# A change to a kernel

A Trainium2 kernel in raw Bass. Each change is traced through the code before it is run; then its result is given, and at the end why.

## The inputs

From the reference program:

~~~python
kernel_name = 'mk_cond_resid_d4_seqx_r8_0f8b9c'
~~~

The reference program's inputs, by name, type and shape:

~~~text
x: float32 [8, 128, 512]
itok_B_0_23: int32 [8]
itok_B_0_15: int32 [8]
itok_B_3_7: int32 [8]
itok_Bx16_0_63: int32 [8, 16]
itok_B_207_1644: int32 [8]
L0_cond_W: float32 [512, 512]
L0_cond_b: float32 [512]
L0_cond_lora_As: float32 [32, 512, 16]
L0_cond_lora_Bs: float32 [32, 16, 512]
L1_cond_weight: float32 [16, 512, 512]
L2_cond_A: float32 [8, 512, 16]
L2_cond_B: float32 [8, 16, 512]
L3_cond_Wq: float32 [4096, 512]
L3_cond_Wk: float32 [1024, 512]
L3_cond_Wv: float32 [1024, 512]
L3_cond_Wo: float32 [512, 4096]
L3_cond_q_norm_w: float32 [128]
L3_cond_k_norm_w: float32 [128]
L3_cond_k_cache: float32 [64, 32, 8, 128]
L3_cond_v_cache: float32 [64, 32, 8, 128]
~~~

## The kernel

This version passes the check below. Parts that the changes do not touch are left out, as marked.

~~~python
from contextlib import ExitStack
import numpy as np
import concourse.bass as bass
from concourse import mybir
ALU = mybir.AluOpType
ACT = mybir.ActivationFunctionType
F32 = mybir.dt.float32
F32R = mybir.dt.float32r
I32 = mybir.dt.int32
P = 128
B = 8
HID = 512
KT = HID // P
RANK = 16
SLOTS0, SLOTS1, SLOTS2 = 32, 16, 8
HQ, HK, D = 32, 8, 128
GROUP = HQ // HK
PAGES, PSIZE, NPP = 64, 32, 16
CACHE = NPP * PSIZE
CCH = CACHE // P
CH = CCH + 1
KEYS = CACHE + P
ROWS_PER_PAGE = PSIZE // CCH
UNITS = HK * B
WQKV = GROUP * D + 2 * D
WCOLS = KT * WQKV + GROUP * HID
WCH = WCOLS // B
AHEAD = B + 1
THETA = 10000.0
EPS = 1e-06
SCALE = 1.0 / float(np.sqrt(D))
LORA_SCALE = 2.0
NEG = -1e30
TWO_PI = 2.0 * np.pi
TURN_A = 6.28125
TURN_B = float(np.float32(np.round((TWO_PI - TURN_A) * 2.0**21) / 2.0**21))
TURN_C = float(TWO_PI - TURN_A - TURN_B)
ROUND_MAGIC = 1.5 * 2.0**23
PI_BELOW = float(np.nextafter(np.float32(np.pi), np.float32(0.0)))
def build(nc, x, x_t, ids0, ids1, ids2, table, lens, w0_t, bias0, lora_a, lora_b, w1_t, w2_b, w2_a,
          w_qkvo, q_norm, k_norm, k_rows, v_rows, inv_freq, row_in_table, ident_in, out):
    ctx = ExitStack()
    with ctx:
        def sem(name):
            return ctx.enter_context(nc.semaphore(name))
        def sb(name, shape, dt=F32, scope=ctx):
            return scope.enter_context(nc.sbuf_tensor(name, shape, dt))
        def pb(name, shape, scope=ctx):
            return scope.enter_context(nc.psum_tensor(name, shape, F32))
# ... lines 50 to 55 left out
        cos_k = sb("cos_k", [P, B, D])
        sin_k = sb("sin_k", [P, B, D])
# ... lines 58 to 66 left out
        xt_dram = nc.dram_tensor("xt_split", [B, P, 2, HID], F32).ap()
# ... lines 68 to 72 left out
        def w_home(chunk):
            return ((chunk >> 3) & 1) * WCOLS + (chunk & 7) * WCH
        w_hi_flat = w_hi[:, :, :].rearrange("p s c -> p (s c)")
        w_lo_flat = w_lo[:, :, :].rearrange("p s c -> p (s c)")
        def weight_high(copy, chunk, raw):
            return copy(w_hi_flat[:, bass.ds(w_home(chunk), WCH)], raw)
        def weight_low(chunk, raw):
            hi = w_hi_flat[:, bass.ds(w_home(chunk), WCH)]
            lo = w_lo_flat[:, bass.ds(w_home(chunk), WCH)]
            return nc.gpsimd.tensor_tensor(lo, raw, hi.bitcast(F32), ALU.subtract)
        with ExitStack() as p1:
            def slot(s):
                return s % 2
            def turns_of_slot(i, s):
                return i + s // 2 + 1
# ... lines 88 to 92 left out
            xbt = sb("xbt", [P, 2, HID], scope=p1)
# ... lines 94 to 115 left out
            wk_row = sb("wk_row", [P, D], scope=p1)
            wq_signed = sb("wq_signed", [P, D], scope=p1)
            wk_signed = sb("wk_signed", [P, D], scope=p1)
            row_f = sb("row_f", [P, B], scope=p1)
            sin_t = sb("sin_t", [P, B, D // 2], scope=p1)
# ... lines 121 to 132 left out
            def psem(name):
                return ctx.enter_context(nc.semaphore(name))
# ... lines 135 to 137 left out
                [psem(f"{name}_{which}") for which in ("even", "odd")] for name in ("x_in", "xt_in", "ab0_in", "w1_in", "ab2_in"))
            ones_set = psem("ones_set")
            w0_hi_out, w0_lo_out = psem("w0_hi_out"), psem("w0_lo_out")
            xt_hi_out, xt_lo_out = psem("xt_hi_out"), psem("xt_lo_out")
            base_done, h0_done, h0_out, l0_done, x1_out = (psem(s) for s in ("base_done", "h0_done", "h0_out", "l0_done", "x1_out"))
            t1_done, t1_out, l1_done, x2_out = (psem(s) for s in ("t1_done", "t1_out", "l1_done", "x2_out"))
            t2_done, t2_out, h2_done, h2_out = (psem(s) for s in ("t2_done", "t2_out", "h2_done", "h2_out"))
            l2_done, x3_out, y_out, t3_done = (psem(s) for s in ("l2_done", "x3_out", "y_out", "t3_done"))
            t3_hi, t3_lo, xt_stored = (psem(s) for s in ("t3_hi", "t3_lo", "xt_stored"))
            tab8_set, pool_step, arg_set, trig_done = (psem(s) for s in ("tab8_set", "pool_step", "arg_set", "trig_done"))
            w_first_in = [psem(f"w_first_in_{which}") for which in ("even", "odd")]
            def one(t, at):
                return t[bass.ds(at, 1)].rearrange("a p k r -> p (a k) r") if len(t.shape) == 4 else t[bass.ds(at, 1)].rearrange("a p c -> (a p) c")
        with ExitStack() as p2:
            kt_hi = sb("kt_hi", [P, KEYS], F32R, scope=p2)
            kt_lo = sb("kt_lo", [P, KEYS], F32R, scope=p2)
            v_hi = sb("v_hi", [P, CH, D], F32R, scope=p2)
            v_lo = sb("v_lo", [P, CH, D], F32R, scope=p2)
            qt_hi = sb("qt_hi", [P, GROUP * P], F32R, scope=p2)
            qt_lo = sb("qt_lo", [P, GROUP * P], F32R, scope=p2)
            prob = sb("prob", [P, GROUP, KEYS], scope=p2)
            pt_hi = sb("pt_hi", [P, CH, GROUP * P], F32R, scope=p2)
            pt_lo = sb("pt_lo", [P, CH, GROUP * P], F32R, scope=p2)
            ot_hi = sb("ot_hi", [P, GROUP * P], F32R, scope=p2)
            ot_lo = sb("ot_lo", [P, GROUP * P], F32R, scope=p2)
            rot_a = sb("rot_a", [P, GROUP + 1, D], scope=p2)
            rot_b = sb("rot_b", [P, GROUP + 1, D], scope=p2)
            rot = sb("rot", [P, GROUP + 1, D], scope=p2)
            key_sum = sb("key_sum", [P, D], scope=p2)
            mask = sb("mask", [P, KEYS], scope=p2)
            junk = sb("junk", [P, GROUP + 1, D], scope=p2)
            sq = sb("sq", [P, GROUP + 1], scope=p2)
            var = sb("var", [P, GROUP + 1], scope=p2)
            rstd = sb("rstd", [P, GROUP + 1], scope=p2)
            q_gain = sb("q_gain", [P, GROUP], scope=p2)
            low = sb("low", [P, GROUP], scope=p2)
            total = sb("total", [P, GROUP], scope=p2)
            inv = sb("inv", [P, GROUP], scope=p2)
            ps_s = pb("ps_s", [P, 3 * 512], p2)
            ps_ring = pb("ps_ring", [P, 2, 512], p2)
            ps_q = pb("ps_q", [P, 512], p2)
            ps_kv = pb("ps_kv", [P, 512], p2)
            ps_o = pb("ps_o", [P, 512], p2)
            def psem(name):
                return ctx.enter_context(nc.semaphore(name))
# ... lines 183 to 193 left out
            pv_done, ot_hi_out, ot_lo_out = psem("pv_done"), psem("ot_hi_out"), psem("ot_lo_out")
            out_proj, y_added, out_in = psem("out_proj"), psem("y_added"), psem("out_in")
            MIDDLE = KEYS - (512 - P)
            CUTS = ((KEYS - MIDDLE, KEYS), (0, KEYS - MIDDLE)), ((0, MIDDLE), (MIDDLE, KEYS))
            def score_slot(h):
                return P + (h % 2) * KEYS
            with nc.Block() as block:
                @block.sync
                def _(sp):
                    def first_input(i, s, first=False, start=False):
                        e, at = 2 * i + s, slot(s)
                        if not first:
                            sp.wait_ge(l0_done, e - 1)
                            sp.nop(nofuse=True)
                        if not start:
                            sp.dma_start(xbt[:, at, :], one(x_t, e)).then_inc(xt_in[at], 16)
                        id0 = sp.value_load(ids[0:1, 0, bass.ds(e, 1)], min_val=0, max_val=SLOTS0 - 1)
                        sp.dma_start(a0[:, at, :, :], one(lora_a, id0)).then_inc(ab0_in[at], 16)
                        sp.dma_start(b0[0:RANK, at, :], one(lora_b, id0)).then_inc(ab0_in[at], 16)
                        if not first:
                            sp.wait_ge(x1_out, e - 1)
                            sp.nop(nofuse=True)
                        sp.dma_start(xb[:, at, :], one(x, e)).then_inc(x_in[at], 16)
                    def second_weights(i, s, first=False):
                        e, at = 2 * i + s, slot(s)
# ... lines 219 to 221 left out
                        id1 = sp.value_load(ids[0:1, 1, bass.ds(e, 1)], min_val=0, max_val=SLOTS1 - 1)
                        sp.dma_start(w1[:, at, :, :], one(w1_t, id1)).then_inc(w1_in[at], 16)
                    def third_adapter(i, s, first=False):
                        e, at = 2 * i + s, slot(s)
                        if not first:
                            sp.wait_ge(l2_done, e - 1)
                            sp.nop(nofuse=True)
                        id2 = sp.value_load(ids[0:1, 2, bass.ds(e, 1)], min_val=0, max_val=SLOTS2 - 1)
                        sp.dma_start(b2[:, at, :, :], one(w2_b, id2)).then_inc(ab2_in[at], 16)
                        sp.dma_start(a2[:, at, :], one(w2_a, id2)).then_inc(ab2_in[at], 16)
                    sp.dma_start(xbt[:, 0, :], one(x_t, 0)).then_inc(xt_in[0], 16)
                    for k in range(KT):
                        sp.dma_start(w0_raw[:, k, :], w0_t[:, k, :]).then_inc(w0_in[k], 16)
                    sp.wait_ge(ids_in, 16)
                    first_input(0, 0, first=True, start=True)
                    for at in (0, 1):
                        sp.dma_start(b0[RANK:RANK + 1, at, :], bias0).then_inc(bias_in, 16)
                    sp.dma_start(ids[:, 1, :], ids1).then_inc(other_ids_in, 16)
                    sp.dma_start(ids[:, 2, :], ids2).then_inc(other_ids_in, 16)
                    sp.dma_start(ident[:, :], ident_in).then_inc(ident_in_place, 16)
                    sp.wait_ge(other_ids_in, 32)
                    second_weights(0, 0, first=True)
                    first_input(0, 1, first=True)
                    def layers(i, s, input_next=True, weights_next=True, first=False, start=False):
                        if input_next:
                            first_input(i, s + 2)
                        if weights_next:
                            second_weights(i, s + 1, first=start)
                        third_adapter(i, s, first=first)
# ... lines 251 to 259 left out
                    def step(n, weights, last, finished):
                        if not last:
                            sp.wait_ge(kv_proj, n + 1)
                            sp.nop(nofuse=True)
                            sp.dma_start(x_s[:, :, :].bitcast(F32), xt_dram[bass.ds((n + 1) & 7, 1), :, :, :].rearrange("a p s c -> p (a s) c")).then_inc(x_s_in, 16)
                        if weights:
                            sp.wait_ge(w_split, n + AHEAD)
                            sp.dma_start(w_raw[:, 0, :], w_qkvo[bass.ds(n + AHEAD, 1), :, :].rearrange("a p c -> p (a c)")).then_inc(w_raw_in, 16)
                        if finished:
                            sp.wait_ge(y_added, n)
                            sp.nop(nofuse=True)
                            sp.dma_start(out[bass.ds((n - 1) & 7, 1), :, :].rearrange("a p c -> p (a c)"),
                                         y[:, bass.ds((n - 1) & 7, 1), :].rearrange("p a c -> p (a c)")).then_inc(out_in, 16)
# ... lines 273 to 283 left out
                def _(pool):
                    steps = [0]
                    def step(ins):
                        steps[0] += 1
                        ins.then_inc(pool_step, 1)
                        pool.wait_ge(pool_step, steps[0])
                    nc.gpsimd.iota(pos[:, :], [[1, CCH], [CCH, P]], base=0, channel_multiplier=0,
                                   allow_small_or_imprecise_dtypes=True)
# ... lines 292 to 296 left out
                    pool.dma_start(wq_row[:, :], q_norm.partition_broadcast(P)).then_inc(tables_in, 16)
                    pool.dma_start(wk_row[:, :], k_norm.partition_broadcast(P)).then_inc(tables_in, 16)
                    step(nc.gpsimd.iota(row_f[:, :], [[0, B]], base=0, channel_multiplier=1,
                                        allow_small_or_imprecise_dtypes=True))
# ... lines 301 to 326 left out
                    def load_chunk(j, at):
                        pool.dma_start(w_raw[:, at, :], one(w_qkvo, 2 * j + at)).then_inc(w_first_in[at], 16)
# ... lines 329 to 348 left out
                    def gather(row, raw, rows, arrived):
                        pool.nop(nofuse=True)
                        nc.gpsimd.indirect_dma_start(
                            raw[:, :], None, rows, bass.IndirectOffsetOnAxis(row[:, 0:1], axis=0)).then_inc(arrived, 16)
# ... lines 353 to 358 left out
                    def next_keys(u):
                        pool.wait_ge(kc_turned, u)
                        next_rows(u)
                        gather(row_s, k_raw, k_rows, k_in)
                    def sum_queries(u, first=False):
                        pool.wait_ge(q_rotated, u + 1)
                        if not first:
                            pool.wait_ge(rot_turned, u)
                        nc.gpsimd.tensor_tensor(rot[:, 0:GROUP, :], rot_a[:, 0:GROUP, :], rot_b[:, 0:GROUP, :], ALU.add).then_inc(q_summed, 1)
                    def norm_factors(u):
                        pool.wait_ge(var_done, u + 1)
                        nc.gpsimd.tensor_tensor(rstd[:, :], var[:, :], neg_half[:, :], ALU.pow).then_inc(rstd_done, 1)
                    def step(n, weights, last, first=False):
                        vl = v_lo[:, 0:CCH, :].rearrange("p c d -> p (c d)")
                        vh = v_hi[:, 0:CCH, :].rearrange("p c d -> p (c d)")
                        pool.wait_ge(v_hi_out, n + 1)
                        nc.gpsimd.tensor_tensor(vl, v_raw[:, :], vh.bitcast(F32), ALU.subtract).then_inc(v_split, 1)
                        if not last:
                            pool.wait_ge(v_split, n + 1)
                            gather(row_s, v_raw, v_rows, v_in)
                        if weights:
                            pool.wait_ge(w_rounded, n + AHEAD + 1)
                            weight_low(n + AHEAD, w_raw[:, 0, :]).then_inc(w_split, 1)
                        if not last:
                            sum_queries(n + 1)
                            norm_factors(n + 1)
# ... lines 385 to 396 left out
                def _(act):
                    def copy(dst, src):
                        return nc.scalar.activation(dst, src, ACT.Copy)
                    act.dma_start(ids[:, 0, :], ids0).then_inc(ids_in, 16)
                    def input_high(i, s, first=False):
                        act.wait_ge(xt_in[slot(s)], 16 * turns_of_slot(i, s))
                        if not first:
                            act.wait_ge(base_done, 2 * i + s)
                        copy(xbt_hi[:, :], xbt[:, slot(s), :]).then_inc(xt_hi_out, 1)
                    def lora_high(e, first=False):
                        act.wait_ge(h0_done, e + 1)
                        if not first:
                            act.wait_ge(l0_done, e)
                        nc.scalar.activation(h0[0:RANK, :], ps_h0[0:RANK, 0:P], ACT.Copy, scale=LORA_SCALE).then_inc(h0_out, 1)
# ... lines 411 to 415 left out
                    def second_turned(e, first=False):
                        act.wait_ge(t2_done, e + 1)
                        if not first:
                            act.wait_ge(h2_done, e)
                        copy(x2t[:, :], ps_t2[:, :]).then_inc(t2_out, 1)
                    def second_low_rank(e, first=False):
                        act.wait_ge(h2_done, e + 1)
                        if not first:
                            act.wait_ge(l2_done, e)
                        copy(h2[:, :], ps_h2[0:RANK, 0:P]).then_inc(h2_out, 1)
                    def third_turned(e, first=False):
                        act.wait_ge(t3_done, e + 1)
                        if not first:
                            act.wait_ge(xt_stored, 16 * e)
                        copy(x3t[:, 0, :], ps_t3[:, :]).then_inc(t3_hi, 1)
                    def store(e):
                        act.wait_ge(t3_lo, e + 1)
                        act.dma_start(one(xt_dram, e), x3t[:, :, :].bitcast(F32)).then_inc(xt_stored, 16)
                    def layers(i, s, t2=True, t1=True, stored=True, h0_next=True, input_next=True, first=False, second=False):
                        t = 2 * i + s
                        if t2:
                            second_turned(t - 1, first=second)
                        if t1:
                            first_turned(t, first=first)
                        if stored:
                            store(t - 2)
                        if t2:
                            second_low_rank(t - 1, first=second)
                        if h0_next:
                            lora_high(t + 1)
                        if input_next:
                            input_high(i, s + 2)
                        if t2:
                            third_turned(t - 1, first=second)
# ... lines 450 to 457 left out
                    with act.Fori(1, B // 2 - 1) as i:
                        layers(i, 0)
                        layers(i, 1)
                    act.wait_ge(arg_set, 1)
                    nc.scalar.activation(sin_t[:, :, :], sin_arg, ACT.Sin)
                    nc.scalar.activation(cos_t[:, :, :], cos_arg, ACT.Sin).then_inc(trig_done, 1)
                    layers(B // 2 - 1, 0, input_next=False)
                    layers(B // 2 - 1, 1, h0_next=False, input_next=False)
                    nc.scalar.activation(exp_warm[:, :], ident[:, 0:1], ACT.Exp)
                    def copy(dst, src):
                        return nc.scalar.activation(dst, src, ACT.Copy)
                    def square(src, h):
                        nc.scalar.activation(junk[:, h, :], src, ACT.Square, accum_out=sq[:, h:h + 1]).then_inc(sq_done, 1)
                    def query_squares(u, heads, first=False):
                        act.wait_ge(q_rotated, u + 1)
                        if not first:
                            act.wait_ge(var_done, u)
                        for h in heads:
                            square(ps_q[:, h * D:(h + 1) * D], h)
                    def key_squares(u):
                        act.wait_ge(kv_proj, u + 1)
                        square(ps_kv[:, 0:D], GROUP)
                    def scale_key(u):
                        act.wait_ge(key_summed, u + 1)
                        act.wait_ge(rstd_done, u + 1)
                        nc.scalar.activation(rot[:, GROUP, :], key_sum[:, :], ACT.Copy, scale=rstd[:, GROUP:GROUP + 1]).then_inc(key_scaled, 1)
                    def cached_high(u, first=False):
                        act.wait_ge(kc_turned, u + 1)
                        if not first:
                            act.wait_ge(scores, GROUP * u)
                        copy(kt_hi[:, 0:CACHE], ps_ring[:, 0, :]).then_inc(kc_hi_out, 1)
                    def rotated_high(u):
                        act.wait_ge(rot_turned, u + 1)
                        copy(qt_hi[:, :], ps_q[:, :])
                        copy(kt_hi[:, CACHE:KEYS], ps_kv[:, 2 * D:3 * D]).then_inc(qt_hi_out, 1)
                    def out_high(u):
                        act.wait_ge(pv_done, u + 1)
                        copy(ot_hi[:, :], ps_o[:, :]).then_inc(ot_hi_out, 1)
                    def exps(n, h):
                        act.wait_ge(low_done, GROUP * n + h + 1)
                        nc.scalar.activation(prob[:, h, :], prob[:, h, :], ACT.Exp, bias=low[:, h:h + 1], scale=-1.0,
                                             accum_out=total[:, h:h + 1]).then_inc(exp_done, 1)
                    def normalize(n, h):
                        act.wait_ge(inv_done, GROUP * n + h + 1)
                        nc.scalar.activation(prob[:, h, :], prob[:, h, :], ACT.Copy, scale=inv[:, h:h + 1]).then_inc(prob_done, 1)
                    def chunk_high(n, c, bank):
                        act.wait_ge(p_turned, CH * n + c + 1)
                        copy(pt_hi[:, c, :], ps_ring[:, bank, :]).then_inc(pt_hi_out, 1)
                    def step(n, last, first=False):
                        if not first:
                            out_high(n - 1)
                        exps(n, 0)
                        exps(n, 1)
                        act.wait_ge(kv_proj, n + 1)
                        copy(v_hi[:, CCH, :], ps_kv[:, D:2 * D]).then_inc(vn_hi_out, 1)
                        normalize(n, 0)
                        normalize(n, 1)
                        if not last:
                            cached_high(n + 1)
                        exps(n, 2)
                        exps(n, 3)
                        normalize(n, 2)
                        normalize(n, 3)
                        if not last:
                            query_squares(n + 1, (0, 1))
                        chunk_high(n, 0, 1)
                        chunk_high(n, 1, 0)
                        if not last:
                            query_squares(n + 1, (2, 3))
                            key_squares(n + 1)
                        chunk_high(n, 2, 1)
                        if not last:
                            scale_key(n + 1)
                        chunk_high(n, 3, 0)
                        chunk_high(n, 4, 1)
                        if not last:
                            rotated_high(n + 1)
                    second_turned(B - 1)
                    store(B - 2)
                    second_low_rank(B - 1)
                    query_squares(0, range(GROUP), first=True)
                    key_squares(0)
                    third_turned(B - 1)
                    store(B - 1)
                    scale_key(0)
                    cached_high(0, first=True)
                    rotated_high(0)
                    step(0, False, first=True)
                    with act.Fori(1, UNITS - 1) as n:
                        step(n, False)
                    step(UNITS - 1, True)
                    out_high(UNITS - 1)
                @block.tensor
                def _(pe):
                    def turn(dst, src, done):
                        for k in range(KT):
                            mm = nc.tensor.transpose(dst[:, k * P:(k + 1) * P], src[:, k * P:(k + 1) * P], ident[:, :])
                        mm.then_inc(done, 1)
# ... lines 556 to 575 left out
                    def lora_out(e, at):
                        pe.wait_ge(h0_out, e + 1)
                        nc.tensor.matmul(ps_l0[:, :], h0[:, :], b0[:, at, :], start=False, stop=True).then_inc(l0_done, 1)
# ... lines 579 to 586 left out
                    def layer_2_in(i, s):
                        at = slot(s)
                        pe.wait_ge(t2_out, 2 * i + s + 1)
                        pe.wait_ge(ab2_in[at], 32 * turns_of_slot(i, s))
                        for k in range(KT):
                            mm = nc.tensor.matmul(ps_h2[0:RANK, 0:P], b2[:, at, k, :], x2t[:, k * P:(k + 1) * P],
                                                  start=(k == 0), stop=(k == KT - 1))
                        mm.then_inc(h2_done, 1)
                    def layer_2_out(e, at):
                        pe.wait_ge(h2_out, e + 1)
                        nc.tensor.matmul(ps_l2[:, :], h2[:, :], a2[:, at, :], start=True, stop=True).then_inc(l2_done, 1)
                    def layers(i, s, l0=True, l1=True, l2=True, second=False):
                        t = 2 * i + s
                        if l2:
                            pe.wait_ge(x2_out, t)
                            turn(ps_t2, x2[:, slot(s - 1), :], t2_done)
                        if l1:
                            pe.wait_ge(x1_out, t + 1)
                            turn(ps_t1, x1[:, slot(s), :], t1_done)
                        if l0:
                            base(t + 1)
                        if l2:
                            layer_2_in(i, s - 1)
                        if l0:
                            lora_in(i, s + 1)
                        if l1:
                            layer_1(i, s)
                        if l2:
                            layer_2_out(t - 1, slot(s - 1))
                        if l0:
                            lora_out(t + 1, slot(s + 1))
                        if l2:
                            pe.wait_ge(x3_out, t)
                            if not second:
                                pe.wait_ge(t3_lo, t - 1)
                            turn(ps_t3, x3, t3_done)
# ... lines 623 to 635 left out
                    def weight_rows(unit, at, size):
                        home = ((unit >> 3) & 1) * WCOLS + at
                        return w_hi_flat[:, bass.ds(home, size)], w_lo_flat[:, bass.ds(home, size)]
# ... lines 639 to 643 left out
                    def project_queries(u, first=False):
                        pe.wait_ge(x_s_in, 16 * (u + 1))
                        if not first:
                            pe.wait_ge(w_split, ((u >> 3) << 3) + B)
                            pe.wait_ge(qt_lo_out, u)
                        project(ps_q[:, :], u, 0, GROUP * D, (0, 1))
                    def project_queries_rest(u):
                        project(ps_q[:, :], u, 0, GROUP * D, (2, 3)).then_inc(q_proj, 1)
                    def project_new_key(u, first=False):
                        if not first:
                            pe.wait_ge(vn_lo_out, u)
                        project(ps_kv[:, 0:2 * D], u, GROUP * D, 2 * D, (0,))
                    def project_new_key_rest(u):
                        project(ps_kv[:, 0:2 * D], u, GROUP * D, 2 * D, (1, 2, 3)).then_inc(kv_proj, 1)
                    def turn_cached(u):
                        pe.wait_ge(k_in, 16 * (u + 1))
                        for c in range(CCH):
                            mm = nc.tensor.transpose(ps_ring[:, 0, c * P:(c + 1) * P], k_raw[:, c * D:(c + 1) * D], ident[:, :])
                        mm.then_inc(kc_turned, 1)
                    def turn_rotated(u):
                        pe.wait_ge(q_summed, u + 1)
                        pe.wait_ge(key_scaled, u + 1)
                        for h in range(GROUP):
                            nc.tensor.transpose(ps_q[:, h * P:(h + 1) * P], rot[:, h, :], ident[:, :])
                        nc.tensor.transpose(ps_kv[:, 2 * D:3 * D], rot[:, GROUP, :], ident[:, :]).then_inc(rot_turned, 1)
                    def score_pair(n, pair):
                        pe.wait_ge(low_done, GROUP * n + 2 * pair)
# ... lines 671 to 692 left out
                    def values(n, c):
                        pe.wait_ge(pt_lo_out, CH * n + c + 1)
                        mm = three(ps_o[:, :], (v_hi[:, c, :], v_lo[:, c, :]), (pt_hi[:, c, :], pt_lo[:, c, :]),
                                   c == 0, c == CH - 1)
                        if c == CH - 1:
                            mm.then_inc(pv_done, 1)
                    def step(n, last, first=False):
                        pe.wait_ge(qt_lo_out, n + 1)
                        pe.wait_ge(kc_lo_out, n + 1)
                        score_pair(n, 0)
                        if not last:
                            project_queries(n + 1)
                            turn_cached(n + 1)
                        score_pair(n, 1)
                        if not last:
                            project_queries_rest(n + 1)
                        if not first:
                            put_out(n - 1)
                        if not last:
                            project_new_key(n + 1)
                        turn_probs(n, 0, 1)
                        pe.wait_ge(kc_lo_out, n + 1 if last else n + 2)
                        turn_probs(n, 1, 0)
                        if not last:
                            project_new_key_rest(n + 1)
                        pe.wait_ge(v_split, n + 1)
                        pe.wait_ge(vn_lo_out, n + 1)
                        if not first:
                            pe.wait_ge(y_added, n)
                        pe.wait_ge(pt_lo_out, CH * n + 1)
                        turn_probs(n, 2, 1)
                        values(n, 0)
                        pe.wait_ge(pt_lo_out, CH * n + 2)
                        turn_probs(n, 3, 0)
                        values(n, 1)
                        pe.wait_ge(pt_lo_out, CH * n + 3)
                        turn_probs(n, 4, 1)
                        if not last:
                            turn_rotated(n + 1)
                        values(n, 2)
                        values(n, 3)
                        values(n, 4)
                    pe.wait_ge(w_split, B)
                    pe.wait_ge(x2_out, B)
                    turn(ps_t2, x2[:, slot(B - 1), :], t2_done)
                    project_queries(0, first=True)
                    layer_2_in(B // 2 - 1, 1)
                    project_queries_rest(0)
                    layer_2_out(B - 1, slot(B - 1))
                    project_new_key(0, first=True)
                    project_new_key_rest(0)
                    pe.wait_ge(x3_out, B)
                    pe.wait_ge(t3_lo, B - 1)
                    turn(ps_t3, x3, t3_done)
                    turn_cached(0)
                    turn_rotated(0)
                    step(0, False, first=True)
                    with pe.Fori(1, UNITS - 1) as n:
                        step(n, False)
                    step(UNITS - 1, True)
                    put_out(UNITS - 1)
                @block.vector
                def _(dve):
                    def rest(dst, src, high):
                        return nc.vector.tensor_tensor(dst, src, high.bitcast(F32), ALU.subtract)
                    def input_low(i, s):
                        dve.wait_ge(xt_hi_out, 2 * i + s + 1)
                        rest(xbt_lo[:, :], xbt[:, slot(s), :], xbt_hi[:, :]).then_inc(xt_lo_out, 1)
                    def third_turned(e):
                        dve.wait_ge(t3_hi, e + 1)
                        rest(x3t[:, 1, :], ps_t3[:, :], x3t[:, 0, :]).then_inc(t3_lo, 1)
                    def first_sum(i, s):
                        dve.wait_ge(l0_done, 2 * i + s + 1)
                        dve.wait_ge(x_in[slot(s)], 16 * turns_of_slot(i, s))
                        nc.vector.tensor_tensor(x1[:, slot(s), :], ps_l0[:, :], xb[:, slot(s), :], ALU.add).then_inc(x1_out, 1)
                    def second_sum(e, at):
                        dve.wait_ge(l1_done, e + 1)
                        nc.vector.tensor_tensor(x2[:, at, :], ps_l1[:, :], x1[:, at, :], ALU.add).then_inc(x2_out, 1)
                    def third_sum(e, at, first=False):
                        dve.wait_ge(l2_done, e + 1)
                        if not first:
                            dve.wait_ge(y_out, e)
                        nc.vector.tensor_tensor(x3[:, :], ps_l2[:, :], x2[:, at, :], ALU.add).then_inc(x3_out, 1)
                    def keep_sum(e):
                        dve.wait_ge(x3_out, e + 1)
                        nc.vector.tensor_copy(y[:, bass.ds(e, 1), :].rearrange("p a c -> p (a c)"), x3[:, :]).then_inc(y_out, 1)
                    def rotary_tables(w, signed, cs, sn):
                        half = D // 2
                        def wide(w, cut):
                            return w[:, cut].rearrange("p (b d) -> p b d", b=1).broadcast_to([P, B, half])
                        for here, there in ((slice(0, half), slice(half, D)), (slice(half, D), slice(0, half))):
                            nc.vector.tensor_tensor(cs[:, :, here], cos_t[:, :, :], wide(w, here), ALU.mult)
                            nc.vector.tensor_tensor(sn[:, :, here], sin_t[:, :, :], wide(signed, there), ALU.mult)
                    def layers(i, s, l0=True, l1=True, l2=True, input_next=True, second=False):
                        t = 2 * i + s
                        if input_next:
                            input_low(i, s + 2)
                        if l1:
                            second_sum(t, slot(s))
                        if l2:
                            dve.wait_ge(x2_out, t)
                            third_sum(t - 1, slot(s - 1), first=second)
                        if l0:
                            dve.wait_ge(x2_out, t)
                            first_sum(i, s + 1)
                        if l2:
                            keep_sum(t - 1)
                        if l2:
                            third_turned(t - 1)
                    nc.vector.memset(h0[:, :], 1.0).then_inc(ones_set, 1)
                    input_low(0, 0)
                    for k in range(KT):
                        dve.wait_ge(w0_hi_out, k + 1)
                        rest(w0_lo[:, k, :], w0_raw[:, k, :], w0_hi[:, k, :]).then_inc(w0_lo_out, 1)
                    input_low(0, 1)
                    first_sum(0, 0)
                    dve.wait_ge(tables_in, 16 * 6)
                    nc.vector.tensor_scalar(tab8[:, :], tab_i[:, :], float(ROWS_PER_PAGE), None, ALU.mult).then_inc(tab8_set, 1)
                    dve.wait_ge(tab8_set, 1)
                    nc.vector.tensor_tensor(
                        row_id[:, :].rearrange("p (g b) -> p g b", g=HK), part_row[:, :].rearrange("p (g b) -> p g b", g=HK),
                        tab8[:, :].rearrange("p (g b) -> p g b", g=1).broadcast_to([P, HK, B]), ALU.add).then_inc(row_id_set, 1)
                    layers(0, 0, l2=False)
                    layers(0, 1, second=True)
                    with dve.Fori(1, B // 2 - 1) as i:
                        layers(i, 0)
                        layers(i, 1)
                    layers(B // 2 - 1, 0, input_next=False)
                    dve.wait_ge(trig_done, 1)
                    rotary_tables(wq_row, wq_signed, cos_q, sin_q)
                    layers(B // 2 - 1, 1, l0=False, input_next=False)
                    rotary_tables(wk_row, wk_signed, cos_k, sin_k)
                    def rest(dst, src, high):
                        return nc.vector.tensor_tensor(dst, src, high.bitcast(F32), ALU.subtract)
                    def set_mask(u):
                        nc.vector.tensor_scalar(mask[:, 0:CACHE], pos[:, :], len_f[:, bass.ds(u & 7, 1)], NEG,
                                                ALU.is_ge, ALU.mult).then_inc(mask_set, 1)
                    def swap(src, heads):
                        return src.rearrange("p (h s d) -> p h s d", h=heads, s=2)
                    def halves(u, table, heads):
                        for o in (0, D // 2):
                            yield slice(o, o + D // 2), slice(D // 2 - o, D - o), table[:, bass.ds(u & 7, 1), o:o + D // 2].broadcast_to([P, heads, D // 2])
                    def rotate_queries(u, first=False):
                        dve.wait_ge(q_proj, u + 1)
                        if not first:
                            dve.wait_ge(q_summed, u)
                        q = ps_q[:, :].rearrange("p (h d) -> p h d", h=GROUP)
                        nc.vector.tensor_tensor(rot_a[:, 0:GROUP, :], q, cos_q[:, bass.ds(u & 7, 1), :].broadcast_to([P, GROUP, D]), ALU.mult)
                    def rotate_queries_rest(u):
                        q = ps_q[:, :].rearrange("p (h d) -> p h d", h=GROUP)
                        for here, there, sines in halves(u, sin_q, GROUP):
                            ins = nc.vector.tensor_tensor(rot_b[:, 0:GROUP, here], q[:, :, there], sines, ALU.mult)
                        ins.then_inc(q_rotated, 1)
                    def variances(u, first=False):
                        dve.wait_ge(sq_done, (GROUP + 1) * (u + 1))
                        if not first:
                            dve.wait_ge(rstd_done, u)
                        nc.vector.tensor_scalar(var[:, :], sq[:, :], 1.0 / D, EPS, ALU.mult, ALU.add).then_inc(var_done, 1)
                    def rotate_key(u, first=False):
                        if not first:
                            dve.wait_ge(key_scaled, u)
                        key = ps_kv[:, 0:D].rearrange("p (h d) -> p h d", h=1)
                        nc.vector.tensor_tensor(rot_a[:, GROUP:, :], key, cos_k[:, bass.ds(u & 7, 1), :], ALU.mult)
                        for here, there, sines in halves(u, sin_k, 1):
                            ins = nc.vector.tensor_tensor(rot_b[:, GROUP:, here], key[:, :, there], sines, ALU.mult)
                        ins.then_inc(key_rotated, 1)
                        dve.wait_ge(key_rotated, u + 1)
                        nc.vector.tensor_tensor(key_sum[:, :], rot_a[:, GROUP, :], rot_b[:, GROUP, :], ALU.add).then_inc(key_summed, 1)
                    def gains(u, first=False):
                        dve.wait_ge(rstd_done, u + 1)
                        nc.vector.tensor_scalar(q_gain[:, :], rstd[:, 0:GROUP], -SCALE, None, ALU.mult).then_inc(gain_done, 1)
                    def values_high(n, first=False):
                        dve.wait_ge(v_in, 16 * (n + 1))
                        if not first:
                            dve.wait_ge(pv_done, n)
                        nc.vector.tensor_copy(v_hi[:, 0:CCH, :].rearrange("p c d -> p (c d)"), v_raw[:, :]).then_inc(v_hi_out, 1)
                    def weights_high(n):
                        dve.wait_ge(w_raw_in, 16 * (n + 1))
                        weight_high(nc.vector.tensor_copy, n + AHEAD, w_raw[:, 0, :]).then_inc(w_rounded, 1)
                    def cached_low(u):
                        dve.wait_ge(kc_hi_out, u + 1)
                        rest(kt_lo[:, 0:CACHE], ps_ring[:, 0, :], kt_hi[:, 0:CACHE]).then_inc(kc_lo_out, 1)
                    def rotated_low(u):
                        dve.wait_ge(qt_hi_out, u + 1)
                        rest(qt_lo[:, :], ps_q[:, :], qt_hi[:, :])
                        rest(kt_lo[:, CACHE:KEYS], ps_kv[:, 2 * D:3 * D], kt_hi[:, CACHE:KEYS]).then_inc(qt_lo_out, 1)
                    def out_low(u):
                        dve.wait_ge(ot_hi_out, u + 1)
                        rest(ot_lo[:, :], ps_o[:, :], ot_hi[:, :]).then_inc(ot_lo_out, 1)
# ... lines 882 to 887 left out
                    def inverse(n, h):
                        dve.wait_ge(exp_done, GROUP * n + h + 1)
                        nc.vector.reciprocal(inv[:, h:h + 1], total[:, h:h + 1]).then_inc(inv_done, 1)
                    def add_out(u):
                        dve.wait_ge(out_proj, u + 1)
                        yb = y[:, bass.ds(u & 7, 1), :].rearrange("p a c -> p (a c)")
                        nc.vector.tensor_tensor(yb, ps_o[:, :], yb, ALU.add).then_inc(y_added, 1)
                    def chunk_low(n, c, bank):
                        dve.wait_ge(pt_hi_out, CH * n + c + 1)
                        rest(pt_lo[:, c, :], ps_ring[:, bank, :], pt_hi[:, c, :]).then_inc(pt_lo_out, 1)
                    def step(n, weights, last, first=False):
                        if not first:
                            out_low(n - 1)
                        dve.wait_ge(mask_set, n + 1)
                        dve.wait_ge(gain_done, n + 1)
                        if not first:
                            dve.wait_ge(p_turned, CH * n)
                        lowest(n, 0)
                        lowest(n, 1)
                        inverse(n, 0)
                        values_high(n, first)
                        inverse(n, 1)
                        dve.wait_ge(vn_hi_out, n + 1)
                        rest(v_lo[:, CCH, :], ps_kv[:, D:2 * D], v_hi[:, CCH, :]).then_inc(vn_lo_out, 1)
                        if weights:
                            weights_high(n)
                        lowest(n, 2)
                        lowest(n, 3)
                        if not last:
                            cached_low(n + 1)
                        inverse(n, 2)
                        if not last:
                            rotate_queries(n + 1)
                        inverse(n, 3)
                        if not last:
                            rotate_queries_rest(n + 1)
                        if not first:
                            add_out(n - 1)
                        if not last:
                            dve.wait_ge(low_done, GROUP * (n + 1))
                            set_mask(n + 1)
                        chunk_low(n, 0, 1)
                        chunk_low(n, 1, 0)
                        if not last:
                            variances(n + 1)
                            rotate_key(n + 1)
                        chunk_low(n, 2, 1)
                        chunk_low(n, 3, 0)
                        chunk_low(n, 4, 1)
                        if not last:
                            gains(n + 1)
                            rotated_low(n + 1)
                    dve.wait_ge(x2_out, B)
                    third_sum(B - 1, slot(B - 1))
                    rotate_queries(0, first=True)
                    rotate_queries_rest(0)
                    keep_sum(B - 1)
                    variances(0, first=True)
                    rotate_key(0, first=True)
                    third_turned(B - 1)
                    nc.vector.memset(mask[:, CACHE:], 0.0)
                    set_mask(0)
                    gains(0)
                    cached_low(0)
                    rotated_low(0)
                    step(0, True, False, first=True)
                    with dve.Fori(1, UNITS - AHEAD) as n:
                        step(n, True, False)
                    with dve.Fori(UNITS - AHEAD, UNITS - 1) as n:
                        step(n, False, False)
                    step(UNITS - 1, False, True)
                    out_low(UNITS - 1)
                    add_out(UNITS - 1)
def kernel(x, itok_B_0_23, itok_B_0_15, itok_B_3_7, itok_Bx16_0_63, itok_B_207_1644, L0_cond_W, L0_cond_b,
# ... lines 962 to 965 left out
    def tiles(a):
        a = np.asarray(a)
        a = a.reshape(*a.shape[:-2], KT, P, a.shape[-1])
        return np.moveaxis(a, -3, -2)
    def swap(a):
        return np.swapaxes(np.asarray(a), -1, -2)
# ... lines 972 to 977 left out
    def cache_rows(a):
        a = np.asarray(a).reshape(PAGES, ROWS_PER_PAGE, CCH, HK, D)
        return a.transpose(3, 0, 1, 2, 4).reshape(HK * PAGES * ROWS_PER_PAGE, CCH * D)
# ... lines 981 to 986 left out
        "x_t": tiles(swap(x)).reshape(B, P, HID),
# ... lines 988 to 1010 left out
    for name, a in arrays.items():
        a = np.ascontiguousarray(a)
        sent[f"{name}_dram"] = a
        args.append(nc.dram_tensor(f"{name}_dram", a.shape, mybir.dt.from_np(a.dtype), kind="ExternalInput").ap())
    args.append(nc.dram_tensor("out_dram", (B, P, HID), F32, kind="ExternalOutput").ap())
# ... lines 1016 to 1019 left out
~~~

## The check

Each version is built for the chip and then run in the instruction-level simulator with its race detector on. The run must end, and the outputs must be finite and agree with the reference within bounds. A version can fail by a data race, a semaphore race, a deadlock, NaN or inf, wrong values, a read of memory that it has not written, or a refusal by the build. The simulator fills memory that was never written with NaN and refuses most reads of bytes that still belong to an earlier tile. The race detector takes semaphore waits and drains, with what follows from them, as order. Queue order serves between TensorE's matmuls and transposes, except in the row-tile case below; on another engine it does not order a compute instruction's write after an earlier compute instruction's read, whatever the distance. It also counts as data races, when nothing orders them, two engines on one PSUM bank and 32-partition quadrant, reads included; two matmuls from different row tiles of one tiling mode into one bank and quadrant; and two Pool instructions in which different Q7 cores both read or both write the same 16 partitions, the cores being counted from each operand's start partition. A wait on an engine's compute instruction covers its earlier compute instructions. Most reads of SBUF or PSUM bytes last written under another tensor's name are refused, padding included.

## Change 1, to the kernel above

~~~diff
--- before.py
+++ after.py
@@ -144,32 +144,33 @@
             t2_done, t2_out, h2_done, h2_out = (psem(s) for s in ("t2_done", "t2_out", "h2_done", "h2_out"))
             l2_done, x3_out, y_out, t3_done = (psem(s) for s in ("l2_done", "x3_out", "y_out", "t3_done"))
             t3_hi, t3_lo, xt_stored = (psem(s) for s in ("t3_hi", "t3_lo", "xt_stored"))
-            tab8_set, pool_step, arg_set, trig_done = (psem(s) for s in ("tab8_set", "pool_step", "arg_set", "trig_done"))
+            tab8_set, pool_step, arg_set, trig_done, tables_set = (
+                psem(s) for s in ("tab8_set", "pool_step", "arg_set", "trig_done", "tables_set"))
             w_first_in = [psem(f"w_first_in_{which}") for which in ("even", "odd")]
             def one(t, at):
                 return t[bass.ds(at, 1)].rearrange("a p k r -> p (a k) r") if len(t.shape) == 4 else t[bass.ds(at, 1)].rearrange("a p c -> (a p) c")
         with ExitStack() as p2:
+            rot_a = sb("rot_a", [P, GROUP + 1, D], scope=p2)
+            rot_b = sb("rot_b", [P, GROUP + 1, D], scope=p2)
+            rot = sb("rot", [P, GROUP + 1, D], scope=p2)
+            key_sum = sb("key_sum", [P, D], scope=p2)
+            junk = sb("junk", [P, GROUP + 1, D], scope=p2)
+            sq = sb("sq", [P, GROUP + 1], scope=p2)
+            var = sb("var", [P, GROUP + 1], scope=p2)
+            rstd = sb("rstd", [P, GROUP + 1], scope=p2)
+            q_gain = sb("q_gain", [P, GROUP], scope=p2)
             kt_hi = sb("kt_hi", [P, KEYS], F32R, scope=p2)
             kt_lo = sb("kt_lo", [P, KEYS], F32R, scope=p2)
+            qt_hi = sb("qt_hi", [P, GROUP * P], F32R, scope=p2)
+            qt_lo = sb("qt_lo", [P, GROUP * P], F32R, scope=p2)
             v_hi = sb("v_hi", [P, CH, D], F32R, scope=p2)
             v_lo = sb("v_lo", [P, CH, D], F32R, scope=p2)
-            qt_hi = sb("qt_hi", [P, GROUP * P], F32R, scope=p2)
-            qt_lo = sb("qt_lo", [P, GROUP * P], F32R, scope=p2)
             prob = sb("prob", [P, GROUP, KEYS], scope=p2)
             pt_hi = sb("pt_hi", [P, CH, GROUP * P], F32R, scope=p2)
             pt_lo = sb("pt_lo", [P, CH, GROUP * P], F32R, scope=p2)
             ot_hi = sb("ot_hi", [P, GROUP * P], F32R, scope=p2)
             ot_lo = sb("ot_lo", [P, GROUP * P], F32R, scope=p2)
-            rot_a = sb("rot_a", [P, GROUP + 1, D], scope=p2)
-            rot_b = sb("rot_b", [P, GROUP + 1, D], scope=p2)
-            rot = sb("rot", [P, GROUP + 1, D], scope=p2)
-            key_sum = sb("key_sum", [P, D], scope=p2)
             mask = sb("mask", [P, KEYS], scope=p2)
-            junk = sb("junk", [P, GROUP + 1, D], scope=p2)
-            sq = sb("sq", [P, GROUP + 1], scope=p2)
-            var = sb("var", [P, GROUP + 1], scope=p2)
-            rstd = sb("rstd", [P, GROUP + 1], scope=p2)
-            q_gain = sb("q_gain", [P, GROUP], scope=p2)
             low = sb("low", [P, GROUP], scope=p2)
             total = sb("total", [P, GROUP], scope=p2)
             inv = sb("inv", [P, GROUP], scope=p2)
@@ -200,12 +201,12 @@
             with nc.Block() as block:
                 @block.sync
                 def _(sp):
-                    def first_input(i, s, first=False, start=False):
+                    def first_input(i, s, first=False):
                         e, at = 2 * i + s, slot(s)
                         if not first:
                             sp.wait_ge(l0_done, e - 1)
                             sp.nop(nofuse=True)
-                        if not start:
+                        if not first:
                             sp.dma_start(xbt[:, at, :], one(x_t, e)).then_inc(xt_in[at], 16)
                         id0 = sp.value_load(ids[0:1, 0, bass.ds(e, 1)], min_val=0, max_val=SLOTS0 - 1)
                         sp.dma_start(a0[:, at, :, :], one(lora_a, id0)).then_inc(ab0_in[at], 16)
@@ -232,8 +233,9 @@
                     sp.dma_start(xbt[:, 0, :], one(x_t, 0)).then_inc(xt_in[0], 16)
                     for k in range(KT):
                         sp.dma_start(w0_raw[:, k, :], w0_t[:, k, :]).then_inc(w0_in[k], 16)
+                    sp.dma_start(xbt[:, 1, :], one(x_t, 1)).then_inc(xt_in[1], 16)
                     sp.wait_ge(ids_in, 16)
-                    first_input(0, 0, first=True, start=True)
+                    first_input(0, 0, first=True)
                     for at in (0, 1):
                         sp.dma_start(b0[RANK:RANK + 1, at, :], bias0).then_inc(bias_in, 16)
                     sp.dma_start(ids[:, 1, :], ids1).then_inc(other_ids_in, 16)
@@ -532,16 +534,16 @@
                         chunk_high(n, 4, 1)
                         if not last:
                             rotated_high(n + 1)
+                    store(B - 2)
                     second_turned(B - 1)
-                    store(B - 2)
-                    second_low_rank(B - 1)
                     query_squares(0, range(GROUP), first=True)
                     key_squares(0)
+                    second_low_rank(B - 1)
+                    cached_high(0, first=True)
+                    scale_key(0)
+                    rotated_high(0)
                     third_turned(B - 1)
                     store(B - 1)
-                    scale_key(0)
-                    cached_high(0, first=True)
-                    rotated_high(0)
                     step(0, False, first=True)
                     with act.Fori(1, UNITS - 1) as n:
                         step(n, False)
@@ -733,19 +735,19 @@
                         values(n, 3)
                         values(n, 4)
                     pe.wait_ge(w_split, B)
+                    project_queries(0, first=True)
+                    project_queries_rest(0)
+                    project_new_key(0, first=True)
+                    project_new_key_rest(0)
                     pe.wait_ge(x2_out, B)
                     turn(ps_t2, x2[:, slot(B - 1), :], t2_done)
-                    project_queries(0, first=True)
+                    turn_cached(0)
                     layer_2_in(B // 2 - 1, 1)
-                    project_queries_rest(0)
                     layer_2_out(B - 1, slot(B - 1))
-                    project_new_key(0, first=True)
-                    project_new_key_rest(0)
+                    turn_rotated(0)
                     pe.wait_ge(x3_out, B)
                     pe.wait_ge(t3_lo, B - 1)
                     turn(ps_t3, x3, t3_done)
-                    turn_cached(0)
-                    turn_rotated(0)
                     step(0, False, first=True)
                     with pe.Fori(1, UNITS - 1) as n:
                         step(n, False)
@@ -782,7 +784,8 @@
                             return w[:, cut].rearrange("p (b d) -> p b d", b=1).broadcast_to([P, B, half])
                         for here, there in ((slice(0, half), slice(half, D)), (slice(half, D), slice(0, half))):
                             nc.vector.tensor_tensor(cs[:, :, here], cos_t[:, :, :], wide(w, here), ALU.mult)
-                            nc.vector.tensor_tensor(sn[:, :, here], sin_t[:, :, :], wide(signed, there), ALU.mult)
+                            ins = nc.vector.tensor_tensor(sn[:, :, here], sin_t[:, :, :], wide(signed, there), ALU.mult)
+                        ins.then_inc(tables_set, 1)
                     def layers(i, s, l0=True, l1=True, l2=True, input_next=True, second=False):
                         t = 2 * i + s
                         if input_next:
@@ -804,8 +807,8 @@
                     for k in range(KT):
                         dve.wait_ge(w0_hi_out, k + 1)
                         rest(w0_lo[:, k, :], w0_raw[:, k, :], w0_hi[:, k, :]).then_inc(w0_lo_out, 1)
+                    first_sum(0, 0)
                     input_low(0, 1)
-                    first_sum(0, 0)
                     dve.wait_ge(tables_in, 16 * 6)
                     nc.vector.tensor_scalar(tab8[:, :], tab_i[:, :], float(ROWS_PER_PAGE), None, ALU.mult).then_inc(tab8_set, 1)
                     dve.wait_ge(tab8_set, 1)
@@ -821,7 +824,6 @@
                     dve.wait_ge(trig_done, 1)
                     rotary_tables(wq_row, wq_signed, cos_q, sin_q)
                     layers(B // 2 - 1, 1, l0=False, input_next=False)
-                    rotary_tables(wk_row, wk_signed, cos_k, sin_k)
                     def rest(dst, src, high):
                         return nc.vector.tensor_tensor(dst, src, high.bitcast(F32), ALU.subtract)
                     def set_mask(u):
@@ -937,19 +939,22 @@
                         if not last:
                             gains(n + 1)
                             rotated_low(n + 1)
+                    dve.wait_ge(tables_set, 1)
+                    rotate_queries(0, first=True)
+                    rotate_queries_rest(0)
+                    rotary_tables(wk_row, wk_signed, cos_k, sin_k)
+                    variances(0, first=True)
+                    dve.wait_ge(tables_set, 2)
+                    rotate_key(0, first=True)
                     dve.wait_ge(x2_out, B)
                     third_sum(B - 1, slot(B - 1))
-                    rotate_queries(0, first=True)
-                    rotate_queries_rest(0)
+                    gains(0)
+                    cached_low(0)
+                    rotated_low(0)
                     keep_sum(B - 1)
-                    variances(0, first=True)
-                    rotate_key(0, first=True)
                     third_turned(B - 1)
                     nc.vector.memset(mask[:, CACHE:], 0.0)
                     set_mask(0)
-                    gains(0)
-                    cached_low(0)
-                    rotated_low(0)
                     step(0, True, False, first=True)
                     with dve.Fori(1, UNITS - AHEAD) as n:
                         step(n, True, False)
~~~

### Trace

1. Hunks in order.
- Semaphores: adds `tables_set`.
- p2 SBUF: `rot_a, rot_b, rot, key_sum, junk, sq, var, rstd, q_gain` move to the front, `qt_*` before `v_*`; sizes stay.
- SP: `first_input` loses `start`; `xbt[:, 1, :]` is loaded ahead (`xt_in[1]`).
- ACT prologue: `store(B-2)` first; squares before `second_low_rank`; `cached_high(0)`, `scale_key(0)`, `rotated_high(0)` before `third_turned(B-1)`.
- PE prologue: unit 0's projections go before `wait_ge(x2_out, B)`; `turn_cached(0)` and `turn_rotated(0)` go before the t3 turn.
- DVE: `rotary_tables` increments `tables_set`; `first_sum(0,0)` and `input_low(0,1)` swap; key tables move after the query rotation; `gains`, `cached_low`, `rotated_low` move before `keep_sum(B-1)`.

2. Input loads. With `first=True`, both calls skip the `x_t` DMA. Slot 0 is loaded by the old line and slot 1 by the new one, so each `xt_in` gets one 16. `first_input(0,2)` has first=False and loads e=2 as before. `input_high(0,1)` waits `xt_in[1] >= 16*1`. The counts agree.

3. Does `first_sum(0,0)` before `input_low(0,1)` deadlock? It needs `l0_done 1` and `x_in[0] 16`. In PE `layers(0,0,l2=False)` waits `x1_out >= 1` before `base(1)`, so `base(1)`, the consumer of the second low half, already comes after this sum. `input_low(0,1)` waits `xt_hi_out 2`, and ACT raises that after `base_done 1`, which covers PE's read of `xbt_lo`. No cycle appears in the printed lines.

4. Does PE wait on something behind itself at `project_queries(0)`? It needs `w_split 8` and `x_s_in 16`. SP's first x_s load is left out; it may wait for stores. The old PE already demanded `x_s_in` before `layer_2_in` of entry 7, so it could require at most the stores through B-2=6. ACT now does `store(6)` first. That needs `t3_lo 7`, made by DVE `third_turned(6)` inside `layers(3,1)`, after PE's t3 turn in its own `layers(3,1)`. All of that precedes the moved projection.

5. The remaining prologue as a chain:
- PE finishes `q_proj 1` and `kv_proj 1`, then needs `x2_out 8`, from `second_sum(7)` in DVE's `layers(3,1)`: done.
- DVE rotates queries after `q_proj 1`, raising `q_rotated 1`.
- ACT `second_turned(7)` needs `t2_done 8` from PE. The squares then give `sq_done 5`.
- DVE `variances(0)` proceeds, and `rotate_key` gives `key_summed 1`.
- PE `turn_cached(0)` gives `kc_turned 1`, `layer_2_in` gives `h2_done 8`, and ACT raises `h2_out 8`. PE `layer_2_out` follows.
- ACT `cached_high`, then `scale_key` with `rstd_done 1` from Pool, gives `key_scaled 1`. PE `turn_rotated(0)` gives `rot_turned 1`.
- DVE `third_sum(7)` needs `l2_done 8`, already given; it raises `x3_out 8`. `cached_low` and `rotated_low` need `kc_hi_out` and `qt_hi_out`, both ahead on ACT.
- PE turns t3, ACT `third_turned(7)` has `xt_stored 112` from stores 0..6, and DVE finishes it.
The chain closes. Pool's prologue is left out, but its printed inputs `q_rotated`, `var_done` and `kc_turned` come no later relative to what it feeds.

6. DVE read after write on the tables. The Trainium skill's VectorE page says the DRAIN does not make a same-engine read-after-write safe. `cos_q, sin_q` are read after `dve.wait_ge(tables_set, 1)`; the increment sits on the last of four instructions and covers the earlier ones. `cos_k, sin_k` are read after `wait_ge(tables_set, 2)`. One engine increments and waits, so no foreign increment can meet the wait. `ins` is bound inside the loop. Closed.

7. SBUF overlays: p2 reuses p1's bytes. In bytes: rot_a 0-2560, rot_b to 5120, rot to 7680, key_sum to 8192, junk to 10752, small ones to about 10850, kt_* to about 15970, qt_* to about 20066. These are written before the last x2t/h2/x3 work of p1. Do they lie over something live? `rot_a` is written after `q_proj 1`, which covers every earlier PE read, including all of base and lora. A tensor such as `w0_hi/w0_lo` (8 KiB each) would be dead by then. What occupies those bytes is in lines left out; nothing printed contradicts dead data there.

8. Are the key tables' sources still intact when read late? `wk_row`, `wk_signed` and `sin_t` come after `xbt` and many left-out lines. Before `tables_set 2`, printed writers into p2 touch only rot_*, junk, sq, var, rstd and kt_hi, all under about 13.4 KiB. Writers above (v, prob, pt, ot, mask) come after DVE has passed that wait. `mask` starts at about 60002 and ends at about 62562, nearly where old `junk` ended (about 62464) and old `low` began. Old `junk` was written even before t3, so this range was already free. Total growth is zero.

9. PSUM of p2: ps_s is banks 0-2, ring 3-4, ps_q 5, ps_kv 6, ps_o 7. Units inside p2: ACT reads ps_q after `q_rotated`; DVE reads ps_kv after `sq_done 5`; PE rewrites ps_q and ps_kv after `q_summed` and `key_scaled`; DVE reads the ring after `kc_hi_out`. No pair of engines meets in one bank.

10. Overlays with p1's banks. In the old order, ps_q was filled while t2 and h2 were live and ps_kv while l2 was live, so they likely sit over first- or second-layer banks. l0, h0 and t1 have been released by waits PE already made. ps_l1's last read is `second_sum(7)`, signalled by `x2_out 8`, which PE no longer awaits before projecting. If ps_l1 were bank 5 or 6, this would race.

11. Two more of that kind. `turn_cached(0)` writes bank 3 while t2, h2, l2 and t3 are yet to be used. And `qt_lo_out 1` now precedes `third_turned(7)`, so `score_pair(0,0)` can write ps_s while ps_t3 is read; t3 would have to sit outside banks 0-2. Ring bank 4 and ps_o are safe for t3, since `turn_probs` and `values` depend on ACT and DVE work of step 0 behind it. The p1 PSUM lines are left out, so none of these becomes a finding.

12. x3t and the final store: `store(B-1)` reads x3t by DMA while later p2 writes go on, as its place is not printed. No printed line puts x3t under them.

13. Weighing: every wait chain and count closes, the new RAW hazards are closed by `tables_set`, and no size grows. The riskiest new accesses are the early writes into ps_q and ps_kv and the early scores against ps_t3, resting on unseen bank order; for ps_q's own users the closing lines are `q_rotated`, `sq_done` and `key_scaled`. A bank conflict is the main alternative. The forecast is a pass.

Verdict before the run: it passes the check (chance of passing: 69 in 100).

### Result

The version passed the check.

## Why change 1 passed

A near version failed with a data race:

~~~text
RaceCondition: Single-core race (core 0)
READ(cos_k) without proper synchronization with prior op WRITE(cos_k) which is DVE instruction #60, but this READ is only synchronized with DVE instructions through #59.
Prior Instruction I-2191 : DVE TensorTensor out=[dt.float32@cos_k_set:[[1024, 128], [128, 8], [1, 64]]] in=[dt.float32@cos_t_set:[[512, 128], [1, 512]], dt.float32@wk_row_set:[[128, 128], [0, 8], [1, 64]]] op=AluOpType.mult 
Current Instruction I-2197 : DVE TensorTensor out=[dt.float32@rot_a_set+512:[[640, 128], [1, 128]]] in=[dt.float32@ps_kv_set:[[512, 128], [1, 128]], dt.float32@cos_k_set:[[1024, 128], [1, 128]]] op=AluOpType.mult 
~~~

From that version to this one:

~~~diff
--- before.py
+++ after.py
@@ -145,5 +145,6 @@
             l2_done, x3_out, y_out, t3_done = (psem(s) for s in ("l2_done", "x3_out", "y_out", "t3_done"))
             t3_hi, t3_lo, xt_stored = (psem(s) for s in ("t3_hi", "t3_lo", "xt_stored"))
-            tab8_set, pool_step, arg_set, trig_done = (psem(s) for s in ("tab8_set", "pool_step", "arg_set", "trig_done"))
+            tab8_set, pool_step, arg_set, trig_done, tables_set = (
+                psem(s) for s in ("tab8_set", "pool_step", "arg_set", "trig_done", "tables_set"))
             w_first_in = [psem(f"w_first_in_{which}") for which in ("even", "odd")]
             def one(t, at):
@@ -784,5 +785,6 @@
                         for here, there in ((slice(0, half), slice(half, D)), (slice(half, D), slice(0, half))):
                             nc.vector.tensor_tensor(cs[:, :, here], cos_t[:, :, :], wide(w, here), ALU.mult)
-                            nc.vector.tensor_tensor(sn[:, :, here], sin_t[:, :, :], wide(signed, there), ALU.mult)
+                            ins = nc.vector.tensor_tensor(sn[:, :, here], sin_t[:, :, :], wide(signed, there), ALU.mult)
+                        ins.then_inc(tables_set, 1)
                     def layers(i, s, l0=True, l1=True, l2=True, input_next=True, second=False):
                         t = 2 * i + s
@@ -938,8 +940,10 @@
                             gains(n + 1)
                             rotated_low(n + 1)
+                    dve.wait_ge(tables_set, 1)
                     rotate_queries(0, first=True)
                     rotate_queries_rest(0)
                     rotary_tables(wk_row, wk_signed, cos_k, sin_k)
                     variances(0, first=True)
+                    dve.wait_ge(tables_set, 2)
                     rotate_key(0, first=True)
                     dve.wait_ge(x2_out, B)
~~~

The easiest place to break is the key table. `rotary_tables(wk_row, wk_signed, cos_k, sin_k)` now stands after `rotate_queries_rest(0)`, close before `rotate_key(0, first=True)`, which reads `cos_k` and `sin_k` on the same engine. `variances(0, first=True)` waits on `sq_done`. ACT's squares follow `q_rotated`, so that wait vouches only for DVE work through the last query rotation, not for tables issued after it.

The near version's message fits exactly. I-2197 reads `cos_k`, is synchronized through #59, and the write I-2191 is #60, the first instruction of the key tables. #59 is likely the one that increments `q_rotated`. This version puts `ins.then_inc(tables_set, 1)` on the last table write and `dve.wait_ge(tables_set, 2)` before the read, covering all four writes.

In the kernel before the change, the key tables preceded the query rotation, so `q_rotated` and then `sq_done` covered them. The query tables have a second protection: `x3_out` 7 follows them, PE waits for it before its unit 0 projection, and `q_proj` brings that order back to DVE.

The rule is in the check's text and the message: DVE queue order is not enough for this read. The Trainium skill's VectorE page agrees that DRAIN does not make a same-engine read-after-write safe.

On a chip. No chip run of this version is shown, and a pass in the simulator leaves that open.

The trace in hindsight. The forecast was right. Step 6 decided it: `tables_set` 1 and 2 close the table reads. One number is false, in step 8: "all under about 13.4 KiB"; the end of `kt_hi` is about 13,410 bytes, 13.1 KiB, and the conclusion holds. Step 10's last claim is false too: PE's `layers` for entry 7 already waits for `x3_out` 7, which `third_sum(6)` raises after `second_sum(7)` on DVE, so that wait covers the last read of `ps_l1` and a bank shared with `ps_q` or `ps_kv` would not race. Steps 7, 10 and 11 rested on left-out p1 allocations, and steps 4 and 5 partly on left-out SP and Pool lines. The pass settles, for the simulator, their doubts about overlays, early PSUM writes and waits.

To carry over. When a table build is moved later on VectorE, find which semaphore value covers its last write before the first read: a wait that returns through another engine covers only what preceded the increment that engine saw.
